# Attention pass: query rows of each group taken from the longest to the shortest, with new lead distances for the relative-position work

A Trainium2 kernel in raw Bass, reviewed for correctness before it was run.

## The reference

~~~python
import numpy as np
import jax
import jax.numpy as jnp
def _softmax(x, axis=-1):
    return jax.nn.softmax(x, axis=axis)
def _gelu(x):
    return jax.nn.gelu(x, approximate=True)
def _silu(x):
    return jax.nn.silu(x)
def _sigmoid(x):
    return jax.nn.sigmoid(x)
def _layernorm(x, axis=-1, eps=1e-05):
    m = jnp.mean(x, axis=axis, keepdims=True)
    v = jnp.var(x, axis=axis, keepdims=True)
    return (x - m) / jnp.sqrt(v + eps)
def _scatter_add(tgt, idx, src, axis=0):
    return tgt.at[idx].add(src)
def _segment_sum(src, seg, n):
    return jax.ops.segment_sum(src, seg, n)
kernel_name = 'mk_seq_preln_d1_jaxref_r8_ed78f1'
def setup_inputs(seed: int=0):
    np.random.seed(seed)
    _w = jnp.asarray
    def _L0_attn_setup():
        import jax, jax.numpy as jnp
        import numpy as np
        N_HEAD = 16
        key = jax.random.key(seed)
        ks = jax.random.split(key, 5)
        B, T, C = (4, 128, 128)
        d = C // N_HEAD
        x = jax.random.normal(ks[0], (B, T, C), dtype=jnp.float32)
        w_attn = jax.random.normal(ks[1], (C, 3 * C), dtype=jnp.float32) * 0.02
        w_proj = jax.random.normal(ks[2], (C, C), dtype=jnp.float32) * 0.02
        embk = 0.02 * jax.random.normal(ks[3], (T, d), dtype=jnp.float32)
        embv = 0.02 * jax.random.normal(ks[4], (T, d), dtype=jnp.float32)
        return {'x': x, 'w_attn': w_attn, 'w_proj': w_proj, 'embk': embk, 'embv': embv}
    _L0_attn_in = _L0_attn_setup()
    def _L0_ffn_setup():
        import jax, jax.numpy as jnp
        import numpy as np
        DIM = 128
        INTER = 128
        N_EXPERTS = 8
        TOPK = 2
        N_SHARED = 2
        key = jax.random.key(seed)
        ks = jax.random.split(key, 10)
        s = 0.02
        return {'x': jax.random.normal(ks[0], (4, 256, DIM), dtype=jnp.float32), 'gate_w': jax.random.normal(ks[1], (N_EXPERTS, DIM), dtype=jnp.float32) * s, 'gate_bias': jax.random.normal(ks[2], (N_EXPERTS,), dtype=jnp.float32) * s, 'w1': jax.random.normal(ks[3], (N_EXPERTS, INTER, DIM), dtype=jnp.float32) * s, 'w3': jax.random.normal(ks[4], (N_EXPERTS, INTER, DIM), dtype=jnp.float32) * s, 'w2': jax.random.normal(ks[5], (N_EXPERTS, DIM, INTER), dtype=jnp.float32) * s, 'sw1': jax.random.normal(ks[6], (N_SHARED * INTER, DIM), dtype=jnp.float32) * s, 'sw3': jax.random.normal(ks[7], (N_SHARED * INTER, DIM), dtype=jnp.float32) * s, 'sw2': jax.random.normal(ks[8], (DIM, N_SHARED * INTER), dtype=jnp.float32) * s}
    _L0_ffn_in = _L0_ffn_setup()
    _d = {'L0_attn_x': _L0_attn_in['x'], 'L0_attn_w_attn': _L0_attn_in['w_attn'], 'L0_attn_w_proj': _L0_attn_in['w_proj'], 'L0_attn_embk': _L0_attn_in['embk'], 'L0_attn_embv': _L0_attn_in['embv'], 'L0_ffn_gate_w': _L0_ffn_in['gate_w'], 'L0_ffn_gate_bias': _L0_ffn_in['gate_bias'], 'L0_ffn_w1': _L0_ffn_in['w1'], 'L0_ffn_w3': _L0_ffn_in['w3'], 'L0_ffn_w2': _L0_ffn_in['w2'], 'L0_ffn_sw1': _L0_ffn_in['sw1'], 'L0_ffn_sw3': _L0_ffn_in['sw3'], 'L0_ffn_sw2': _L0_ffn_in['sw2']}
    _x0 = _d['L0_attn_x']
    _d['L0_attn_x'] = jax.random.normal(jax.random.fold_in(jax.random.key(seed), 1), (8, 512, 128), dtype=_x0.dtype)
    del _x0
    return _d
def reference(L0_attn_x, L0_attn_w_attn, L0_attn_w_proj, L0_attn_embk, L0_attn_embv, L0_ffn_gate_w, L0_ffn_gate_bias, L0_ffn_w1, L0_ffn_w3, L0_ffn_w2, L0_ffn_sw1, L0_ffn_sw3, L0_ffn_sw2):
    def _L0_attn_ref(x, w_attn, w_proj, embk, embv):
        import jax, jax.numpy as jnp
        import numpy as np
        N_HEAD = 16
        B, T, C = x.shape
        H = N_HEAD
        d = C // H
        qkv = x @ w_attn
        q, k, v = jnp.split(qkv, 3, axis=2)
        q = q.reshape(B, T, H, d).transpose(0, 2, 1, 3)
        k = k.reshape(B, T, H, d).transpose(0, 2, 1, 3)
        v = v.reshape(B, T, H, d).transpose(0, 2, 1, 3)
        idx = jnp.arange(T)
        rel = jnp.tril(idx[:, None] - idx[None, :])
        rk = embk[rel]
        rv = embv[rel]
        scale = 1.0 / np.sqrt(d).astype(np.float32)
        att = jnp.einsum('bhtd,bhsd->bhts', q, k) * scale + jnp.einsum('bhtd,tsd->bhts', q, rk)
        causal = idx[None, :] <= idx[:, None]
        att = jnp.where(causal[None, None], att, -jnp.inf)
        att = jax.nn.softmax(att, axis=-1)
        y = jnp.einsum('bhts,bhsd->bhtd', att, v) + jnp.einsum('bhts,tsd->bhtd', att, rv)
        y = y.transpose(0, 2, 1, 3).reshape(B, T, C)
        return y @ w_proj
    def _L0_ffn_ref(x, gate_w, gate_bias, w1, w3, w2, sw1, sw3, sw2):
        import jax, jax.numpy as jnp
        import numpy as np
        DIM = 128
        INTER = 128
        N_EXPERTS = 8
        TOPK = 2
        N_SHARED = 2
        shape = x.shape
        xt = x.reshape(-1, shape[-1])
        scores = jax.nn.softmax((xt @ gate_w.T).astype(jnp.float32), axis=-1)
        _, idx = jax.lax.top_k(scores + gate_bias, TOPK)
        weights = jnp.take_along_axis(scores, idx, axis=1).astype(x.dtype)
        y = jnp.zeros_like(xt)
        for e in range(N_EXPERTS):
            gate_e = jnp.sum(jnp.where(idx == e, weights, 0.0), axis=1)
            h = jax.nn.silu(xt @ w1[e].T) * (xt @ w3[e].T)
            y = y + gate_e[:, None] * (h @ w2[e].T)
        z = jax.nn.silu(xt @ sw1.T) * (xt @ sw3.T) @ sw2.T
        return (y + z).reshape(shape)
    x = L0_attn_x
    x = x + _L0_attn_ref(_layernorm(x, axis=-1), L0_attn_w_attn, L0_attn_w_proj, L0_attn_embk, L0_attn_embv)
    x = x + _L0_ffn_ref(_layernorm(x, axis=-1), L0_ffn_gate_w, L0_ffn_gate_bias, L0_ffn_w1, L0_ffn_w3, L0_ffn_w2, L0_ffn_sw1, L0_ffn_sw3, L0_ffn_sw2)
    return x
_drawn_inputs = setup_inputs
def setup_inputs(seed=0):
    import zlib
    import numpy as np
    out = dict(_drawn_inputs(seed))
    spreads = {}
    factors = {'L0_attn_w_attn': 8.0,
     'L0_attn_w_proj': 8.0,
     'L0_attn_embk': 8.0,
     'L0_attn_embv': 8.0,
     'L0_ffn_gate_w': 8.0,
     'L0_ffn_gate_bias': 8.0,
     'L0_ffn_w1': 8.0,
     'L0_ffn_w3': 8.0,
     'L0_ffn_w2': 8.0,
     'L0_ffn_sw1': 6.881,
     'L0_ffn_sw3': 6.836,
     'L0_ffn_sw2': 6.84}
    for name, (base, spread) in spreads.items():
        noise = np.random.default_rng([zlib.crc32(name.encode()), seed]).standard_normal(out[name].shape)
        drawn = base * np.exp(spread * noise) if base else spread * noise
        out[name] = jnp.asarray(drawn.astype(out[name].dtype))
    for name, factor in factors.items():
        out[name] = (out[name] * factor).astype(out[name].dtype)
    return out
~~~

## The kernel before

This version passed the check below.

Parts that the change does not touch are left out, as marked.

~~~python
from contextlib import ExitStack
import numpy as np
import concourse.bass as bass
from concourse import mybir
F32 = mybir.dt.float32
BF16 = mybir.dt.bfloat16
ALU = mybir.AluOpType
ACT = mybir.ActivationFunctionType
AX = mybir.AxisListType
P = 128
B, T, C = 8, 512, 128
H, D = 16, 8
NI = T // P
NREL = 128
TILES = B * NI
SCALE = 1.0 / np.sqrt(np.float32(D))
EPS = 1e-5
BIG = 1e30
GB = 2
G = B // GB
NH = GB * H
QUADS = NH // 4
Q_PART = [0, 0, 1, 1, 2, 0]
K_PART = [0, 1, 0, 1, 0, 2]
NPART = len(Q_PART)
KR = D * NPART
VD = D + 1
E = 8
TOPK = 2
NSH = 2
CH = 512
GI = G * NI
NQ = GI * QUADS
NEAR = 5
RSLOTS = 5
WSLOTS = 8
PROBS = 5
MINS = 32
MISC = 3
HEADS_OF = [4, 2, 1, 1]
UNITS = [(q, w) for q in range(NQ) for w in range(4 // HEADS_OF[q // QUADS % NI])]
NU = len(UNITS)
FIRST = [UNITS.index((q, 0)) for q in range(NQ)] + [NU]
def row(q):
    return q // QUADS % NI
def last(q):
    return FIRST[q + 1] - 1
def heads_before(m):
    return sum(HEADS_OF[row(q)] for q, w in UNITS[:m])
HEADS_BEFORE = [heads_before(m) for m in range(NU + 1)]
def rel_slots():
    at = []
    for q in range(NQ):
        ahead = 5 if row(q) == 0 else 6
        at.append(max(0, FIRST[q] - ahead, *at[-1:]))
    return at
REL_SLOT = rel_slots()
RVN = 4
AV_LAG = 5
RV_TAIL = (7, 8, 9, 10)
def rv_slot(e, c):
    if e + 1 < GI:
        return last(QUADS * (e + 1) + (3 if row(QUADS * (e + 1)) == 0 else 1) + c) + AV_LAG
    return NU - 1 + RV_TAIL[c]
SLOTS = rv_slot(GI - 1, RVN - 1) + 14
def schedule():
    due = []
    for q in range(NQ):
        due.append((REL_SLOT[q], 1, ("rel", q)))
        due.append((last(q) + AV_LAG, 0, ("av", q)))
    for e in range(GI):
        for c in range(RVN):
            due.append((rv_slot(e, c), 2, ("rv", e, c)))
        for n, op in enumerate((("yt", e, 0), ("yt", e, 1), ("yb", e), ("pj", e))):
            due.append((rv_slot(e, RVN - 1) + (2, 3, 5, 7)[n], 3, op))
    due.sort(key=lambda d: d[:2])
    ops = [[] for m in range(SLOTS)]
    bank, before, holder = {}, {}, [None] * MISC
    free = [0] * MISC
    late = {}
    for m in range(SLOTS):
        for item in [d for d in due if d[0] <= m]:
            slot, rank, (kind, *what) = item
            line = "post" if rank == 3 else kind
            if late.get(line) == m or (kind == "rel" and m and any(op[0] == "rel" for op in ops[m])):
                continue
            use, hold = (kind, *what), 1 if kind in ("rel", "yb") else 2
            if kind == "av":
                use, hold = ("av", what[0] // 4), (last(what[0] + 3) + AV_LAG - m + 2 if what[0] % 4 == 0 else 0)
            if kind == "rv":
                use, hold = ("rv", what[0]), (rv_slot(what[0], RVN - 1) - m + 2 if what[1] == 0 else 0)
            if use not in bank:
                n = min(range(MISC), key=lambda k: (free[k], k))
                if free[n] > m and m:
                    late[line] = m
                    continue
                bank[use] = n
                if holder[n] is not None:
                    before[use] = holder[n]
                holder[n], free[n] = use, m + hold
            ops[m].append((kind, *what))
            due.remove(item)
    assert not due
    return ops, bank, before
OPS, BANK, BEFORE = schedule()
SLOT_OF = {op: m for m in range(SLOTS) for op in OPS[m]}
REL_AT = [SLOT_OF["rel", q] for q in range(NQ)]
READ_AT = [max(REL_AT[q] + 3, FIRST[max(q - NEAR + 1, 0)]) if REL_AT[q] else 0 for q in range(NQ)]
def on_act(m):
    q, w = UNITS[m]
    return row(q) > 0 and w % 2 == 1
COPIES = {flag: [0] + [sum(on_act(n) == flag for n in range(m + 1)) for m in range(NU)] for flag in (True, False)}
def wait(engine, signal, n):
    if n > 0:
        engine.wait_ge(signal, n)
def qkv_part(nc, t, x, w_attn, w_proj, e_k, e_k127, e_k127h, e_v, e_v127, part_of_row, qk_rows, v_dram, w_slots):
    with ExitStack() as ctx:
        sb = lambda name, shape, dt: ctx.enter_context(nc.sbuf_tensor(name, shape, dt))
        sem = lambda name: ctx.enter_context(nc.semaphore(name))
        ps = lambda name, shape: ctx.enter_context(nc.psum_tensor(name, shape, F32))
        GT = GB * NI
        w_sb = sb("w_attn_sb", [P, 3 * C], F32)
        xs = sb("xs", [P, TILES, C], F32)
        sq = sb("sq", [P, GT, C], F32)
        stat = sb("stat", [P, 5, TILES], F32)
        rstd = sb("rstd", [P, TILES], F32)
        xnT = sb("xnT", [P, 2, GT * P], F32)
        parts = sb("parts", [P, 2, 2, 3, GT * P], BF16)
        k32 = sb("k32", [P, 2, GT * P], F32)
        rest = sb("rest", [P, 2, 2, GT * P], F32)
        vg = sb("vg", [P, 2, GT, H, VD], F32)
        ek = sb("ek", [KR, NREL], F32)
        ekr = sb("ekr", [KR, 2, NREL], F32)
        ekp = sb("ekp", [KR, 3, NREL], BF16)
        k127 = sb("k127", [KR, 1], F32)
        k127h = sb("k127h", [P, 1], F32)
        nk127h = sb("nk127h", [P, 1], F32)
        eps = sb("eps", [P, 1], F32)
        v127 = sb("v127", [P, C], F32)
        rowsel = sb("rowsel", [KR, 3], F32)
        xT_ps = ps("xT_ps", [P, 2, 512])
        q_ps = ps("q_ps", [P, 2, 512])
        k_ps = ps("k_ps", [P, 2, 512])
        v_ps = ps("v_ps", [P, 2, 512])
        w_in = sem("w_in")
        vec_in = sem("vec_in")
        tab_in = sem("tab_in")
        wp_in = sem("wp_in")
        bias_done = sem("bias_done")
        id_done = sem("id_done")
        x_in = [sem(f"x_in{g}") for g in range(G)]
        sum_done = sem("sum_done")
        xc_done = sem("xc_done")
        sq_done = sem("sq_done")
        ssq_done = sem("ssq_done")
        sd_done = sem("sd_done")
        rstd_done = sem("rstd_done")
        xn_done = sem("xn_done")
        xT_ready = sem("xT_ready")
        xnT_done = sem("xnT_done")
        q_ready = sem("q_ready")
        k_ready = sem("k_ready")
        v_ready = sem("v_ready")
        p1_done = sem("p1_done")
        k32_done = sem("k32_done")
        rest_done = sem("rest_done")
        p2_done = sem("p2_done")
        p3_done = sem("p3_done")
        vg_done = sem("vg_done")
        out_done = [sem(f"out_done{n}") for n in range(2)]
        tab = sem("tab")
# ... lines 172 to 175 left out
        NOUT = 2 * NPART + 1
# ... lines 177 to 298 left out
        def _(dve):
# ... lines 300 to 356 left out
                nc.vector.scalar_tensor_tensor(out=t["te"][0:KR, :], in0=ekp[:, 2, :], scalar=rowsel[:, 2:3],
                                               in1=ekr[:, 1, :], op0=ALU.mult, op1=ALU.add).then_inc(tab, 1)
            nc.vector.memset(eps[:, :], EPS)
            dve.wait_ge(vec_in, 16 * 2)
            nc.vector.tensor_scalar(nk127h[:, :], k127h[:, :], -1.0, None, ALU.mult).then_inc(bias_done, 1)
            stats(0)
            for g in range(G):
                if g + 1 < G:
                    stats(g + 1)
                else:
                    tables()
                split(g)
def attention_part(nc, t, x, qk_rows, v_dram, w_slots, x1_dram):
    with ExitStack() as ctx:
        sb = lambda name, shape, dt: ctx.enter_context(nc.sbuf_tensor(name, shape, dt))
        ps = lambda name, shape: ctx.enter_context(nc.psum_tensor(name, shape, F32))
        sem = lambda name: ctx.enter_context(nc.semaphore(name))
        ident, te, tv, wp, qkb, near = t["ident"], t["te"], t["tv"], t["wp"], t["qkb"], t["near"]
        vb = sb("vb", [P, 2, GB * NI, H * VD], F32)
        xr = sb("xr", [P, 2, GB, C], F32)
        relS = sb("relS", [P, RSLOTS, 2, P, 2], F32)
        nmin = sb("nmin", [P, MINS], F32)
        prob = sb("prob", [P, PROBS, T], F32)
        pT = sb("pT", [P, 2, 4, T], F32)
        ptmp = sb("ptmp", [P, 4, P], F32)
        pcT = sb("pcT", [P, 2, P, NH], F32)
        y = sb("y", [P, 2, GB, T], F32)
        rvn = sb("rvn", [P, NH, D], F32)
        rden = sb("rden", [P, 2, 4, 4], F32)
        ysum = sb("ysum", [P, 2, H, D], F32)
        yn = sb("yn", [P, GB, C], F32)
        ynT = sb("ynT", [P, GB, P], F32)
        x1 = sb("x1", [P, 2, GB, C], F32)
        qk_ps = ps("qk_ps", [P, 3, 512])
        tp_ps = ps("tp_ps", [P, 2, 512])
        misc_ps = ps("misc_ps", [P, MISC, 512])
        qkb_in = [sem(f"qkb_in{n}") for n in range(QUADS)]
        v_in = [sem(f"v_in{n}") for n in range(2)]
        xr_in = [sem(f"xr_in{n}") for n in range(2)]
        x1_out = [sem(f"x1_out{n}") for n in range(2)]
        w_out = [sem(f"w_out{n}") for n in range(WSLOTS)]
        near_in = [sem(f"near_in{n}") for n in range(NEAR)]
        rel_ready = sem("rel_ready")
        rel_done = sem("rel_done")
        qk_ready = sem("qk_ready")
        min_done = sem("min_done")
        exp_done = sem("exp_done")
        tp_ready = sem("tp_ready")
        pTa_done = sem("pTa_done")
        pTv_done = sem("pTv_done")
        ptmp_done = sem("ptmp_done")
        pc_done = sem("pc_done")
        av_done = sem("av_done")
        av_copied = sem("av_copied")
        rv_ready = sem("rv_ready")
        rvn_done = sem("rvn_done")
        yt_ready = sem("yt_ready")
        rden_done = sem("rden_done")
        ysum_done = sem("ysum_done")
        yn_done = sem("yn_done")
        yb_ready = sem("yb_ready")
        ynT_done = sem("ynT_done")
        pj_ready = sem("pj_ready")
        x1_done = sem("x1_done")
        x_tiles = x.rearrange("b (i p) c -> p b i c", p=P)
        x1_tiles = x1_dram.rearrange("b (i p) c -> p b i c", p=P)
        def wait_copied(engine, m):
            wait(engine, pTa_done, COPIES[True][m + 1])
            wait(engine, pTv_done, COPIES[False][m + 1])
        READ = {
            "rel": lambda q: (rel_done, q + 1),
            "av": lambda n: (av_copied, n + 1),
            "rv": lambda e: (rvn_done, e + 1),
            "yt": lambda e, b: (ysum_done, GB * e + b + 1),
            "yb": lambda e: (ynT_done, e + 1),
            "pj": lambda e: (x1_done, e + 1),
        }
        def take(pe, *use):
            if use in BEFORE:
                kind, *what = BEFORE[use]
                pe.wait_ge(*READ[kind](*what))
            return misc_ps[:, BANK[use], :]
        def misc(*use):
            return misc_ps[:, BANK[use], :]
        with nc.Block() as block:
            @block.sync
            def _(sp):
                def load_qk(g, u):
                    if g:
                        sp.wait_ge(qk_ready, last(GI // G * QUADS * (g - 1) + QUADS * (NI - 1) + u) + 1)
                    b, h = divmod(4 * u, H)
                    src = qk_rows[:, :, h:h + 4, g * GB + b, :, :].rearrange("r d h k t -> (r d) h (k t)")
                    dst = qkb[0:KR, 4 * u:4 * u + 4, :, :].rearrange("p h k t -> p h (k t)")
                    sp.dma_start(dst, src).then_inc(qkb_in[u], 16)
                def load_v(g):
                    if g >= 2:
                        sp.wait_ge(av_done, NI * QUADS * (g - 1))
                    sp.dma_start(vb[:, g % 2, :, :], v_dram[:, g * GB * NI:(g + 1) * GB * NI, :]).then_inc(v_in[g % 2], 16)
                def put_rel(q):
                    k = q % WSLOTS
                    sp.wait_ge(rel_done, q + 1)
                    if q >= WSLOTS:
                        sp.wait_ge(near_in[(q - WSLOTS) % NEAR], 16 * ((q - WSLOTS) // NEAR + 1))
                    whole = w_slots[k]
                    pitch = 4 * P * 2
                    dst = bass.AP(whole.tensor, whole.offset + 2, [[pitch + 2, P], [2 * P * 2, 2], [1, 2 * P]])
                    sp.dma_start(dst, relS[:, q % RSLOTS, :, :, :].rearrange("p a j h -> p a (j h)")).then_inc(w_out[k], 16)
                def get_near(q):
                    k = q % WSLOTS
                    c = P if row(q) == 0 else 0
                    sp.wait_ge(w_out[k], 16 * (q // WSLOTS + 1))
                    if q >= NEAR:
                        sp.wait_ge(min_done, HEADS_BEFORE[FIRST[q - NEAR + 1]])
                    sp.dma_start(near[:, q % NEAR, :, 2 * P + c:4 * P, :].rearrange("p a c h -> p a (c h)"),
                                 w_slots[k][:, :, c:2 * P, :].rearrange("p a c h -> p a (c h)")
                                 ).then_inc(near_in[q % NEAR], 16)
                def load_residual(e):
                    g, i = divmod(e, NI)
                    wait(sp, x1_done, e - 1)
                    sp.dma_start(xr[:, e % 2, :, :], x_tiles[:, g * GB:(g + 1) * GB, i, :]).then_inc(xr_in[e % 2], 16)
                def store(e):
                    g, i = divmod(e, NI)
                    sp.wait_ge(x1_done, e + 1)
                    sp.dma_start(x1_tiles[:, g * GB:(g + 1) * GB, i, :], x1[:, e % 2, :, :]).then_inc(x1_out[e % 2], 16)
                for u in range(3):
                    load_qk(0, u)
                for m in range(SLOTS):
                    for q in range(NQ):
                        if READ_AT[q] == m > 0:
                            get_near(q)
                    for q in range(NQ):
                        if REL_AT[q] == m:
                            put_rel(q)
                        if REL_AT[q] == m == 0:
                            if q + 3 < QUADS:
                                load_qk(0, q + 3)
                            if q:
                                get_near(q - 1)
                    if m == 0:
                        get_near(REL_AT.count(0) - 1)
                        for u in range(REL_AT.count(0) + 2, QUADS):
                            load_qk(0, u)
                        load_v(0)
                    for q in range(NQ):
                        if m == last(q) + 1 and row(q) == NI - 1 and q // QUADS // NI + 1 < G:
                            load_qk(q // QUADS // NI + 1, q % QUADS)
                        if m == last(q) + 8 and q % (NI * QUADS) == 0 and q // QUADS // NI + 1 < G:
                            load_v(q // QUADS // NI + 1)
                    for e in range(GI):
                        if m == SLOT_OF["yt", e, 0]:
                            load_residual(e)
                        if m == SLOT_OF["pj", e] + 3:
                            store(e)
                assert SLOT_OF["pj", GI - 1] + 3 < SLOTS
                for n in range(2):
                    sp.wait_ge(x1_out[n], 16 * GI // 2)
            @block.gpsimd
            def _(pool):
                def near_probs(q):
                    e, u = divmod(q, QUADS)
                    i = row(q)
                    wait_copied(pool, last(q))
                    if u == 0 and e >= 2:
                        pool.wait_ge(rv_ready, RVN * (e - 1))
                    dst = pcT[:, e % 2, :, 4 * u:4 * u + 4].rearrange("p t h -> p h t")
                    if i == 0:
                        nc.gpsimd.tensor_copy(dst, pT[:, q % 2, :, 0:P]).then_inc(pc_done, 1)
                        return
                    near_q = q - QUADS * (e // NI + 1)
                    wait(pool, pc_done, q)
                    nc.gpsimd.affine_select(out=ptmp[:, :, :], in_=pT[:, q % 2, :, (i - 1) * P:i * P],
                                            compare_op=ALU.is_gt, fill=0.0, base=0, pattern=[[0, 4], [-1, P]],
                                            channel_multiplier=1).then_inc(ptmp_done, 1)
                    pool.wait_ge(ptmp_done, near_q + 1)
                    nc.gpsimd.tensor_tensor(dst, ptmp[:, :, :], pT[:, q % 2, :, i * P:(i + 1) * P],
                                            ALU.add).then_inc(pc_done, 1)
                for q in range(NQ):
                    near_probs(q)
            @block.tensor
            def _(pe):
                def rel(q):
                    e, u = divmod(q, QUADS)
                    i = row(q)
                    if i == 0:
                        pe.wait_ge(qkb_in[u], 16 * (e // NI + 1))
                    bank = take(pe, "rel", q)
                    for h in range(4):
                        ins = nc.tensor.matmul(bank[:, h * P:(h + 1) * P], qkb[:, 4 * u + h, 0, i * P:(i + 1) * P],
                                               te[:, :], start=True, stop=True)
                    ins.then_inc(rel_ready, 1)
                def qk(m):
                    q, w = UNITS[m]
                    i, u = row(q), q % QUADS
                    wide = (i + 1) * P
                    wait(pe, exp_done, m - 2)
                    for h in range(HEADS_OF[i]):
                        n = 4 * u + HEADS_OF[i] * w + h
                        ins = nc.tensor.matmul(qk_ps[:, m % 3, h * wide:(h + 1) * wide],
                                               qkb[:, n, 0, i * P:(i + 1) * P], qkb[:, n, 1, 0:wide],
                                               start=True, stop=True)
                    ins.then_inc(qk_ready, 1)
                def tp(m):
                    q, w = UNITS[m]
                    i = row(q)
                    if m >= 2:
                        wait_copied(pe, m - 2)
                    pe.wait_ge(exp_done, m + 1)
                    for n in range(HEADS_OF[i] * (i + 1)):
                        ins = nc.tensor.transpose(tp_ps[:, m % 2, n * P:(n + 1) * P],
                                                  prob[:, m % PROBS, n * P:(n + 1) * P], ident[:, :])
                    ins.then_inc(tp_ready, 1)
                def av(q):
                    e, u = divmod(q, QUADS)
                    g, i = divmod(e, NI)
                    b, a = divmod(u, 4)
                    if a == 0:
                        take(pe, "av", q // 4)
                    if i == 0 and u == 0:
                        pe.wait_ge(v_in[g % 2], 16 * (g // 2 + 1))
                    bank = misc("av", q // 4)
                    wait_copied(pe, last(q))
                    for j in range(i + 1):
                        for h in range(4):
                            n = 4 * a + h
                            ins = nc.tensor.matmul(bank[32 * h:32 * h + VD, a * P:(a + 1) * P],
                                                   vb[:, g % 2, b * NI + j, n * VD:(n + 1) * VD],
                                                   pT[:, q % 2, h, j * P:(j + 1) * P],
                                                   start=(a == 0 and j == 0), stop=(a == 3 and j == i),
                                                   skip_group_check=True)
                    ins.then_inc(av_done, 1)
                def rv(e, c):
                    if c == 0:
                        pe.wait_ge(pc_done, QUADS * (e + 1))
                        take(pe, "rv", e)
                    bank = misc("rv", e)
                    lot = 32 // RVN
                    for a in range(lot * c, lot * (c + 1)):
                        for tq in range(4):
                            tau = 32 * tq + a
                            ins = nc.tensor.matmul(bank[32 * tq:32 * tq + NH, a * D:(a + 1) * D], pcT[:, e % 2, tau, :],
                                                   tv[:, tau, :], start=True, stop=True)
                    ins.then_inc(rv_ready, 1)
                def yt(e, b):
                    pe.wait_ge(av_copied, GB * e + b + 1)
                    bank = take(pe, "yt", e, b)
                    for u in range(4):
                        ins = nc.tensor.transpose(bank[:, u * P:(u + 1) * P], y[:, e % 2, b, u * P:(u + 1) * P],
                                                  ident[:, :])
                    ins.then_inc(yt_ready, 1)
                def yb(e):
                    pe.wait_ge(yn_done, GB * (e + 1))
                    bank = take(pe, "yb", e)
                    for b in range(GB):
                        ins = nc.tensor.transpose(bank[:, b * P:(b + 1) * P], yn[:, b, :], ident[:, :])
                    ins.then_inc(yb_ready, 1)
                def pj(e):
                    pe.wait_ge(ynT_done, e + 1)
                    bank = take(pe, "pj", e)
                    for b in range(GB):
                        ins = nc.tensor.matmul(bank[:, b * C:(b + 1) * C], ynT[:, b, :], wp[:, :], start=True, stop=True)
                    ins.then_inc(pj_ready, 1)
                do = {"rel": rel, "av": av, "rv": rv, "yt": yt, "yb": yb, "pj": pj}
                for kind, *what in OPS[0]:
                    do[kind](*what)
                for m in range(SLOTS):
                    if m < NU:
                        qk(m)
                    if 0 <= m - 3 < NU:
                        tp(m - 3)
                    for kind, *what in OPS[m] if m else []:
                        do[kind](*what)
            @block.scalar
            def _(act):
                def rel_copy(q):
                    act.wait_ge(rel_ready, q + 1)
                    if q >= RSLOTS:
                        k = q - RSLOTS
                        act.wait_ge(w_out[k % WSLOTS], 16 * (k // WSLOTS + 1))
                    nc.scalar.activation(relS[:, q % RSLOTS, :, :, :].rearrange("p a j h -> p a h j"),
                                         misc("rel", q).rearrange("p (a h j) -> p a h j", a=2, h=2),
                                         ACT.Copy).then_inc(rel_done, 1)
                def pT_copy(m):
                    q, w = UNITS[m]
                    i = row(q)
                    n, wide = HEADS_OF[i], (i + 1) * P
                    act.wait_ge(tp_ready, m + 1)
                    wait(act, av_done, q - 1)
                    wait(act, pc_done, q - 1)
                    nc.scalar.activation(pT[:, q % 2, n * w:n * (w + 1), 0:wide],
                                         tp_ps[:, m % 2, 0:n * wide].rearrange("p (h s) -> p h s", h=n),
                                         ACT.Copy).then_inc(pTa_done, 1)
                def exp(m):
                    i = row(UNITS[m][0])
                    wide = (i + 1) * P
                    wait(act, tp_ready, m - PROBS + 1)
                    act.wait_ge(min_done, HEADS_BEFORE[m + 1])
                    for h in range(HEADS_OF[i]):
                        k = HEADS_BEFORE[m] + h
                        ins = nc.scalar.activation(prob[:, m % PROBS, h * wide:(h + 1) * wide],
                                                   qk_ps[:, m % 3, h * wide:(h + 1) * wide], ACT.Exp,
                                                   bias=nmin[:, k % MINS:k % MINS + 1], scale=-1.0)
                    ins.then_inc(exp_done, 1)
                def av_copy(n):
                    e, b = divmod(n, GB)
                    act.wait_ge(av_done, 4 * n + 4)
                    if e >= 2:
                        act.wait_ge(yt_ready, n - 2 * GB + 1)
                    nc.scalar.activation(y[:, e % 2, b, :], misc("av", n), ACT.Copy).then_inc(av_copied, 1)
                def turned_copy(e):
                    act.wait_ge(yb_ready, e + 1)
                    wait(act, pj_ready, e)
                    nc.scalar.activation(ynT[:, :, :], misc("yb", e)[:, 0:GB * P].rearrange("p (b t) -> p b t", b=GB),
                                         ACT.Copy).then_inc(ynT_done, 1)
                for kind, q in OPS[0]:
                    rel_copy(q)
                for m in range(SLOTS):
                    if 0 <= m - 4 < NU and on_act(m - 4):
                        pT_copy(m - 4)
                    if m < NU:
                        exp(m)
                    for kind, *what in OPS[m] if m else []:
                        if kind == "rel":
                            rel_copy(*what)
                        if kind == "av" and what[0] % 4 == 3:
                            av_copy(what[0] // 4)
                        if kind == "yb":
                            turned_copy(*what)
            @block.vector
            def _(dve):
                def pT_copy(m):
                    q, w = UNITS[m]
                    i = row(q)
                    n, wide = HEADS_OF[i], (i + 1) * P
                    dve.wait_ge(tp_ready, m + 1)
                    wait(dve, av_done, q - 1)
# ... lines 692 to 695 left out
                def scores_min(m):
                    q, w = UNITS[m]
                    i = row(q)
                    wide = (i + 1) * P
                    dve.wait_ge(qk_ready, m + 1)
                    if w == 0:
                        dve.wait_ge(near_in[q % NEAR], 16 * (q // NEAR + 1))
                    for h in range(HEADS_OF[i]):
                        k = HEADS_BEFORE[m] + h
                        a, r = divmod(HEADS_OF[i] * w + h, 2)
                        scores = qk_ps[:, m % 3, h * wide:(h + 1) * wide]
                        nc.vector.tensor_tensor_reduce(out=scores, in0=scores, in1=near[:, q % NEAR, a, 4 * P - wide:4 * P, r],
# ... lines 708 to 737 left out
                for m in range(SLOTS):
                    if 0 <= m - 4 < NU and not on_act(m - 4):
                        pT_copy(m - 4)
                    if m < NU:
                        scores_min(m)
                    for kind, *what in OPS[m - 1] if m else []:
                        if kind == "rv" and what[1] == RVN - 1:
                            near_values(what[0])
                        if kind == "yt":
# ... lines 747 to 749 left out
def expert_part(nc, t, x1_dram, gate_w, gate_bias, w1, w3, w2, out):
    NM = NSH + E
    with ExitStack() as ctx:
        sb = lambda name, shape, dt: ctx.enter_context(nc.sbuf_tensor(name, shape, dt))
        signals = []
        def sem(name):
            signals.append(ctx.enter_context(nc.semaphore(name)))
            return signals[-1]
        ps = lambda name, shape: ctx.enter_context(nc.psum_tensor(name, shape, F32))
        CT = CH // P
        NG = 4
        LT = TILES // NG
        TURNS = 2
        CHUNKS = TILES // CT // TURNS
        NY = E + 1
        AC = 1 + CT * E
# ... lines 766 to 794 left out
        w_in = ctx.enter_context(nc.semaphore("w2_in"))
        x1_in = [ctx.enter_context(nc.semaphore(f"x1_in{n}")) for n in range(NG)]
        order_done = ctx.enter_context(nc.semaphore("order_done"))
        sum_done = ctx.enter_context(nc.semaphore("sum2_done"))
        mean_done = ctx.enter_context(nc.semaphore("mean2_done"))
        xc_done = ctx.enter_context(nc.semaphore("xc2_done"))
        ssq_done = ctx.enter_context(nc.semaphore("ssq2_done"))
        var_done = ctx.enter_context(nc.semaphore("var2_done"))
        sd_done = ctx.enter_context(nc.semaphore("sd2_done"))
        rstd_done = ctx.enter_context(nc.semaphore("rstd2_done"))
# ... lines 805 to 821 left out
        def additions(k):
            return AC * (k // NY) + 1 + CT * (k % NY) if k >= 0 else 0
        def held(c):
            return (c - 1) % 2
        def scales(dve, at, j, buf):
            wait(dve, xn_done, j - 1)
# ... lines 828 to 854 left out
        NCHAIN = 2 + 3 + 5 * TOPK + TOPK - 1 + 1
        wide = lambda r: red[:, r, :].unsqueeze(2).to_broadcast([P, CT, E])
        rows = lambda v: v[:, :].unsqueeze(1).to_broadcast([P, CT, E])
        def chained(dve, j, first):
            step = [NCHAIN * j + first]
            def then(ins):
                step[0] += 1
                ins.then_inc(chain, 1)
                dve.wait_ge(chain, step[0])
            return then
        def gates_shift(dve, j):
            then = chained(dve, j, 0)
# ... lines 867 to 953 left out
        with nc.Fori(0, TURNS) as g:
            def following(c):
                return (g * CHUNKS + c + 1) * CT if c + 1 < CHUNKS else ((g + 1) % TURNS) * CHUNKS * CT
            with nc.Block() as block:
                @block.sync
# ... lines 959 to 966 left out
                def _(pe):
# ... lines 968 to 978 left out
                    def product(c, u):
                        k = NY * c + u
                        ms = (0, 1) if u == 0 else (u + 1,)
                        pe.wait_ge(hT_done, NM * c + ms[-1] + 1)
                        wait(pe, acc_done, additions(k - 2))
# ... lines 984 to 989 left out
                    for c in range(CHUNKS):
                        for m in range(NM):
                            hidden(c, m)
                            if m == 0 and c:
                                product(c - 1, NY - 1)
                            if m >= 2:
# ... lines 996 to 1018 left out
                def _(dve):
                    def hidden(c, m):
# ... lines 1021 to 1023 left out
                        if k >= 4:
                            cb, mb = divmod(k - 4, NM)
                            dve.wait_ge(y_ready, NY * cb + max(mb - 1, 0) + 1)
                        nc.vector.tensor_tensor(hT[:, k % 4, :], silu[:, k % 2, :], h3_ps[:, k % 2, :],
                                                ALU.mult).then_inc(hT_done, 1)
                    def add(c, u):
                        k = NY * c + u
                        dve.wait_ge(y_ready, k + 1)
                        if u == 0:
                            wait(dve, out_done[c % 2], 16 * (c // 2))
                            ys = y_ps[:, k % 2, :].rearrange("p (n c) -> p n c", c=C)
                            nc.vector.tensor_tensor(acc[:, c % 2, :, :], ys,
                                                    x1s[:, bass.ds((g * CHUNKS + c) * CT, CT), :],
                                                    ALU.add).then_inc(acc_done, 1)
                            return
                        wait(dve, gates_done, c)
                        for n in range(CT):
                            dve.wait_ge(acc_done, AC * c + 1 + (CT * (u - 2) + n + 1 if u > 1 else 0))
                            nc.vector.scalar_tensor_tensor(out=acc[:, c % 2, n, :],
                                                           in0=y_ps[:, k % 2, n * P:(n + 1) * P],
                                                           scalar=gates[:, held(c), n, u - 1:u], in1=acc[:, c % 2, n, :],
                                                           op0=ALU.mult, op1=ALU.add).then_inc(acc_done, 1)
                    for c in range(CHUNKS):
                        for m in range(NM):
                            if m == 0:
                                scales(dve, following(c), c, c % 2)
                            hidden(c, m)
                            if m == 0 and c:
                                add(c - 1, NY - 1)
                            if m >= 2:
# ... lines 1054 to 1064 left out
def block_kernel(nc, x, w_attn, w_proj, e_k, e_k127, e_k127h, e_v, e_v127, part_of_row, gate_w, gate_bias, w1, w3, w2,
                 out):
    qk_rows = nc.dram_tensor("qk_rows", [NPART, D, H, B, 2, T], BF16, kind="Internal").ap()
    w_slots = nc.dram_tensor("w_slots", [WSLOTS, P, 2, 2 * P, 2], F32, kind="Internal").ap()
    v_dram = nc.dram_tensor("v_dram", [P, TILES, H * VD], F32, kind="Internal").ap()
    x1_dram = nc.dram_tensor("x1_dram", [B, T, C], F32, kind="Internal").ap()
    with ExitStack() as ctx:
        sb = lambda name, shape, dt: ctx.enter_context(nc.sbuf_tensor(name, shape, dt))
# ... lines 1073 to 1081 left out
def kernel(**inputs):
# ... lines 1083 to 1090 left out
    arrays = {
# ... lines 1092 to 1094 left out
        "e_k": np.tile(ek[::-1].T, (len(K_PART), 1)),
        "e_k127": np.tile(ek[-1], len(K_PART))[:, None],
        "e_k127h": np.repeat(ek[-1], H)[:, None],
        "e_v": ev[turn],
        "e_v127": np.broadcast_to(np.tile(ev[-1], H), (P, C)),
# ... lines 1100 to 1108 left out
    for name, v in arrays.items():
        v = np.ascontiguousarray(v)
        feed[f"in_{name}"] = v
        args.append(nc.dram_tensor(f"in_{name}", v.shape, mybir.dt.from_np(v.dtype), kind="ExternalInput").ap())
    args.append(nc.dram_tensor("out_0", x.shape, F32, kind="ExternalOutput").ap())
    block_kernel(nc, *args)
    r = run_bass_kernel_spmd(nc, [feed], core_ids=[0])
    return r.results[0]["out_0"]
~~~

## The change

The attention part now walks each batch group's four query rows from row 3 down to row 0. The wide rows therefore come first, and the short ones overlap the change of group. `row()` and `UNITS` carry the reversal, and every place that took the row from `e % NI` now calls `row(q)` or tests for the first or last step of a group. Relative-position products are issued 8 or 10 units ahead, so that their DRAM round trip is hidden in the new order.

~~~diff
--- before.py
+++ after.py
@@ -37,22 +37,22 @@
 PROBS = 5
 MINS = 32
 MISC = 3
 HEADS_OF = [4, 2, 1, 1]
-UNITS = [(q, w) for q in range(NQ) for w in range(4 // HEADS_OF[q // QUADS % NI])]
+UNITS = [(q, w) for q in range(NQ) for w in range(4 // HEADS_OF[NI - 1 - q // QUADS % NI])]
 NU = len(UNITS)
 FIRST = [UNITS.index((q, 0)) for q in range(NQ)] + [NU]
 def row(q):
-    return q // QUADS % NI
+    return NI - 1 - q // QUADS % NI
 def last(q):
     return FIRST[q + 1] - 1
 def heads_before(m):
     return sum(HEADS_OF[row(q)] for q, w in UNITS[:m])
 HEADS_BEFORE = [heads_before(m) for m in range(NU + 1)]
 def rel_slots():
     at = []
     for q in range(NQ):
-        ahead = 5 if row(q) == 0 else 6
+        ahead = 8 if row(q) <= 1 else 10
         at.append(max(0, FIRST[q] - ahead, *at[-1:]))
     return at
 REL_SLOT = rel_slots()
 RVN = 4
@@ -470,13 +470,13 @@
                     sp.dma_start(near[:, q % NEAR, :, 2 * P + c:4 * P, :].rearrange("p a c h -> p a (c h)"),
                                  w_slots[k][:, :, c:2 * P, :].rearrange("p a c h -> p a (c h)")
                                  ).then_inc(near_in[q % NEAR], 16)
                 def load_residual(e):
-                    g, i = divmod(e, NI)
+                    g, i = e // NI, row(QUADS * e)
                     wait(sp, x1_done, e - 1)
                     sp.dma_start(xr[:, e % 2, :, :], x_tiles[:, g * GB:(g + 1) * GB, i, :]).then_inc(xr_in[e % 2], 16)
                 def store(e):
-                    g, i = divmod(e, NI)
+                    g, i = e // NI, row(QUADS * e)
                     sp.wait_ge(x1_done, e + 1)
                     sp.dma_start(x1_tiles[:, g * GB:(g + 1) * GB, i, :], x1[:, e % 2, :, :]).then_inc(x1_out[e % 2], 16)
                 for u in range(3):
                     load_qk(0, u)
@@ -497,9 +497,9 @@
                         for u in range(REL_AT.count(0) + 2, QUADS):
                             load_qk(0, u)
                         load_v(0)
                     for q in range(NQ):
-                        if m == last(q) + 1 and row(q) == NI - 1 and q // QUADS // NI + 1 < G:
+                        if m == last(q) + 1 and row(q) == 0 and q // QUADS // NI + 1 < G:
                             load_qk(q // QUADS // NI + 1, q % QUADS)
                         if m == last(q) + 8 and q % (NI * QUADS) == 0 and q // QUADS // NI + 1 < G:
                             load_v(q // QUADS // NI + 1)
                     for e in range(GI):
@@ -521,9 +521,9 @@
                     dst = pcT[:, e % 2, :, 4 * u:4 * u + 4].rearrange("p t h -> p h t")
                     if i == 0:
                         nc.gpsimd.tensor_copy(dst, pT[:, q % 2, :, 0:P]).then_inc(pc_done, 1)
                         return
-                    near_q = q - QUADS * (e // NI + 1)
+                    near_q = q - QUADS * (e // NI)
                     wait(pool, pc_done, q)
                     nc.gpsimd.affine_select(out=ptmp[:, :, :], in_=pT[:, q % 2, :, (i - 1) * P:i * P],
                                             compare_op=ALU.is_gt, fill=0.0, base=0, pattern=[[0, 4], [-1, P]],
                                             channel_multiplier=1).then_inc(ptmp_done, 1)
@@ -536,9 +536,9 @@
             def _(pe):
                 def rel(q):
                     e, u = divmod(q, QUADS)
                     i = row(q)
-                    if i == 0:
+                    if e % NI == 0:
                         pe.wait_ge(qkb_in[u], 16 * (e // NI + 1))
                     bank = take(pe, "rel", q)
                     for h in range(4):
                         ins = nc.tensor.matmul(bank[:, h * P:(h + 1) * P], qkb[:, 4 * u + h, 0, i * P:(i + 1) * P],
@@ -566,13 +566,13 @@
                                                   prob[:, m % PROBS, n * P:(n + 1) * P], ident[:, :])
                     ins.then_inc(tp_ready, 1)
                 def av(q):
                     e, u = divmod(q, QUADS)
-                    g, i = divmod(e, NI)
+                    g, i = e // NI, row(q)
                     b, a = divmod(u, 4)
                     if a == 0:
                         take(pe, "av", q // 4)
-                    if i == 0 and u == 0:
+                    if e % NI == 0 and u == 0:
                         pe.wait_ge(v_in[g % 2], 16 * (g // 2 + 1))
                     bank = misc("av", q // 4)
                     wait_copied(pe, last(q))
                     for j in range(i + 1):
~~~

## The check

The check is the build for the chip, then a run in the instruction-level simulator with its race detector on. The run must end, and the outputs must be finite and agree with the reference within bounds. The ways it can end:

A. it passes
B. a data race: two accesses to the same memory (SBUF, PSUM or DRAM) that nothing orders, a PSUM bank conflict among them
C. a semaphore race: a wait that different increments can meet, or an increment or clear that is not ordered with a wait and can change what the wait sees
D. deadlock or hang: instructions wait on each other for ever, whether the build finds the cycle, the simulator stops, or the run times out
E. NaN or inf turns up in an output or on the way
F. wrong values: finite, but they differ from the reference by more than the check allows
G. a read of memory that was never written or still holds another tile's data, or an access out of bounds
H. the build refuses the kernel: no space, an operand or instruction that the hardware rules do not allow, or a check of the builder such as low-precision accumulation
I. the chip stops the program with an error

## The review, before the run

**Geometry.** `QUADS` = 8, `NI` = 4, `NQ` = 128. A group now has 32 + 32 + 16 + 8 = 88 units. `FIRST[q]` = 4q for q < 8, `FIRST[24]` = 80 and `FIRST[32]` = 88.

**Found safe**
- `load_residual` and `store` take `i` from `row(QUADS * e)`, so input and output tiles agree.
- `near_q = q - QUADS * (e // NI)` counts earlier quads that are not row 0. The row-0 step now comes last in a group, so the `ptmp_done` target is exact.
- `av` waits for `v_in` when `e % NI == 0`. `load_v(g)` waits for `av_done` of group g-2.
- `near` slots: `get_near` waits for `min_done` of quad q-5. Row 0 loads and reads only the last P columns.
- `w_slots`: `put_rel(q)` waits for `near_in` of q-8. That read comes earlier in SP order, for example `READ_AT[24]` = 75 against `REL_AT[32]` = 80.
- Arithmetic, dtypes and PSUM bank assignment keep their rules. Every `misc_ps` reuse goes through `BEFORE`.

**Least trusted: the start of the SP stream.** With `ahead` = 10, `REL_SLOT` begins 0, 0, 0, 2, 6, so `REL_AT.count(0)` is 3. It was 6 before.

The slot-0 loop runs `load_qk(0, q + 3)` for q = 0, 1, 2, which loads u = 3, 4, 5. The code after it is `for u in range(REL_AT.count(0) + 2, QUADS)`, which loads u = 5, 6, 7. Quad 5 is therefore loaded twice. In the old order the loop gave 3..7 and the range was `range(8, 8)`, which is empty.

Both DMAs write `qkb[0:KR, 20:24, :, :]`. SP waits only on `w_out` between them, in `get_near(1)` and `get_near(2)`, and never on `qkb_in[5]`. The Trainium skill's page on DMA bandwidth and descriptors says that sharing a queue does not order two DMAs' writes; only the completion semaphore does. This is an unordered write against write in SBUF.

The consumer is exposed too. `rel(5)` waits for `qkb_in[5]` ≥ 16, which either load can satisfy, so the PE read is not ordered after the other load. The semaphore then stays 16 too high: group 1's wait for 32 is already met before `load_qk(1, 5)` is issued.

**Second fault: the change of group.** `load_qk(1, 0)` is issued at SP slot `last(24) + 1` = 81.
- `REL_SLOT[31]` is 87 - 8 = 79. `REL_SLOT[32]` is max(78, 79) = 79.
- One rel is allowed per slot, so rel 31 takes slot 79 and rel 32 moves to slot 80.
- At slot 80, `av` group 5 holds one bank until 86. The `rv` bank and the rel bank are both free at 80, so rel 32 gets a bank and `REL_AT[32]` = 80.

PE at slot 80 runs `pe.wait_ge(qkb_in[u], 16 * (e // NI + 1))`, which needs 32 on `qkb_in[0]`. SP at slot 80 is in `put_rel(32)`, waiting for `rel_done` ≥ 33. That needs the ACT copy of the same PE product. The load that PE needs sits behind `put_rel(32)` in SP order, so the three engines wait in a ring. In the old order the load stood at slot 60 and the rel at about 83.

**Which shows first.** The double load happens in the first slots of attention, and the ring closes only at unit 80. A detector that checks each access as it runs stops on the overlapping `qkb` writes. If it defers its findings to the end of the run, the hang shows instead. If it treats one queue's DMAs as ordered, the ambiguous `qkb_in[5]` wait is the next candidate.

Chances: A 2%, B 47%, C 14%, D 32%, E 1%, F 2%, G 1%, H 1%, I 0%.

Forecast: B

## The result

The version failed with a data race.

~~~text
RaceCondition: Single-core race (core 0)
WRITE(qkb) without proper synchronization with prior op WRITE(qkb) that updates qkb_in5 to 16, but this WRITE only waited on qkb_in5 >= 0. Both are SDMA packets (numbered per (queue, engine) ring, over the whole run, in the order their producers registered them): prior is packets on HWDGE queue of SP (qSPDynamicHW) engines 0,1,2,3,4,5,6,7,8,9,10,11,12,13,14,15 (#81 on engine 0); current is packets on HWDGE queue of SP (qSPDynamicHW) engines 0,1,2,3,4,5,6,7,8,9,10,11,12,13,14,15 (#84 on engine 0): same ring (engine 0), but no packet from #81 up to (not including) #84 carries DMB or WB, and a bi [cut]
Prior Instruction I-498 :  SP DMACopy out=[dt.bfloat16@qkb_set+20480:[[32768, 48], [1024, 4], [1, 1024]]] in=[dt.bfloat16@qk_rows_set+33792:[[131072, 48], [8192, 4], [1, 1024]]] queue=qSPDynamicHW mode=Copy oob_is_err=True cce_op=AluOpType.bypass single_packet=False ant_dge_precooked=True  update:S[qkb_in5]+=16
Current Instruction I-503 :  SP DMACopy out=[dt.bfloat16@qkb_set+20480:[[32768, 48], [1024, 4], [1, 1024]]] in=[dt.bfloat16@qk_rows_set+33792:[[131072, 48], [8192, 4], [1, 1024]]] queue=qSPDynamicHW mode=Copy oob_is_err=True cce_op=AluOpType.bypass single_packet=False ant_dge_precooked=True  update:S[qkb_in5]+=16
~~~

## The repair

A later version passed the same check. Against the failing version:

~~~diff
--- before.py
+++ after.py
@@ -46,19 +46,20 @@
 def last(q):
     return FIRST[q + 1] - 1
 def heads_before(m):
     return sum(HEADS_OF[row(q)] for q, w in UNITS[:m])
 HEADS_BEFORE = [heads_before(m) for m in range(NU + 1)]
 def rel_slots():
     at = []
     for q in range(NQ):
         ahead = 8 if row(q) <= 1 else 10
-        at.append(max(0, FIRST[q] - ahead, *at[-1:]))
+        reload = last(q - QUADS) + 4 if q // QUADS % NI == 0 and q >= QUADS else 0
+        at.append(max(reload, FIRST[q] - ahead, *at[-1:]))
     return at
 REL_SLOT = rel_slots()
 RVN = 4
 AV_LAG = 5
 RV_TAIL = (7, 8, 9, 10)
 def rv_slot(e, c):
     if e + 1 < GI:
         return last(QUADS * (e + 1) + (3 if row(QUADS * (e + 1)) == 0 else 1) + c) + AV_LAG
     return NU - 1 + RV_TAIL[c]
@@ -488,19 +489,19 @@
                         if REL_AT[q] == m:
                             put_rel(q)
                         if REL_AT[q] == m == 0:
                             if q + 3 < QUADS:
                                 load_qk(0, q + 3)
                             if q:
                                 get_near(q - 1)
                     if m == 0:
                         get_near(REL_AT.count(0) - 1)
-                        for u in range(REL_AT.count(0) + 2, QUADS):
+                        for u in range(REL_AT.count(0) + 3, QUADS):
                             load_qk(0, u)
                         load_v(0)
                     for q in range(NQ):
                         if m == last(q) + 1 and row(q) == 0 and q // QUADS // NI + 1 < G:
                             load_qk(q // QUADS // NI + 1, q % QUADS)
                         if m == last(q) + 8 and q % (NI * QUADS) == 0 and q // QUADS // NI + 1 < G:
                             load_v(q // QUADS // NI + 1)
                     for e in range(GI):
                         if m == SLOT_OF["yt", e, 0]:
~~~

## Which parts matter

Each of these was run through the same check:

- only the part of the repair at lines 55 to 55 (from `at.append(max(0, FIRST[q] - ahead, *at[-1:]))`) of the failing version: failed with a data race, as before
- only the part of the repair at lines 497 to 497 (from `for u in range(REL_AT.count(0) + 2, QUADS):`) of the failing version: deadlocked ("DeadlockException: Deadlock detected! / simulate(): machine quiescent with 5 timeline(s) still parked — deadlock: /   core 0 I-10396: parked on SemWait { wait: SyncWait { sync_type: semaphore, id: 161, ant_name: Some("rel_ready"), wait_mode: sem_ge_imm, wait_value: Some(33), wait_reg: None }, receive_overhead_ns: 4 }")

## Why

**The double load.** `row()` now gives row 3 to the first eight quads. `HEADS_OF[3]` is 1, so each of them has four units and `FIRST[q]` is 4q. With `ahead = 8 if row(q) <= 1 else 10`, `REL_SLOT` starts 0, 0, 0, 2, 6. `REL_AT.count(0)` is therefore 3.

In slot 0 the SP loop calls `load_qk(0, q + 3)` for q = 0, 1, 2, which loads u = 3, 4, 5. Then `for u in range(REL_AT.count(0) + 2, QUADS):` loads u = 5, 6, 7. Quad 5 is loaded twice.

The start bound was already one too low before the change. The count was then 6, the loop had loaded 3 to 7, and `range(8, 8)` was empty. Changing `ahead` and the row order exposed it.

**The message.** One `qkb` quad is 4 × 1024 elements per partition, so the offset 20480 in both instructions is u = 5. Both read the same `qk_rows` slice. Between them SP calls `get_near(1)` and `get_near(2)`, which wait on `w_out` and never on `qkb_in[5]`. Hence "this WRITE only waited on qkb_in5 >= 0", while the earlier load takes that semaphore to 16. Sharing a ring did not satisfy the detector.

**The repair of this fault.** Line 497 becomes `range(REL_AT.count(0) + 3, QUADS)`, which loads 6 and 7. Each quad is then loaded once. This is a cure: the second write is gone, and the extra 16 on `qkb_in[5]` goes with it. The run with only the other part still failed with a data race as before, so the `reload` lines do nothing for it.

**The fault behind it.** With only line 497 repaired, the kernel deadlocked on "rel_ready" at 33. By the schedule, rel 31 takes slot 79 and rel 32 takes slot 80.

- In SP order, `put_rel(32)` stands in slot 80. `load_qk(1, 0)` stands after it, in slot `last(24) + 1` = 81.
- PE in `rel(32)` waits for 32 on `qkb_in[0]`, which that later load supplies.
- ACT in `rel_copy(32)` waits for `rel_ready` at 33, which PE supplies.
- SP in `put_rel(32)` waits for `rel_done` at 33, which ACT supplies.

The repair's `reload = last(q - QUADS) + 4` puts rel 32 at slot 84 or later, after SP has reached the load in slot 81. By the same count rel 33 fell in slot 82 with its own load, where `put_rel` comes first. The formula covers it as well.

Both parts are needed to pass. Only the change to line 497 concerns the reported race.

**Not settled.** The deadlock message prints only one of five parked timelines. The PE and SP waits are read from the code. No run shows a value changed by the extra 16 on `qkb_in[5]`.

## On a chip

The overlapping writes carry the same bytes from the same `qk_rows` slice, so the overlap by itself should not change a value, although the Trainium skill's page on DMA bandwidth and descriptors says that two DMAs on one queue are not ordered without the completion semaphore. The waits are another matter: increments from both loads could make up the 16 that `rel(5)` waits for while part of quad 5 has not landed. The extra 16 on `qkb_in[5]` could let group 1's wait for 32 pass before its load has landed, but the ring of waits, which this version also contains, would hang a chip before that, at rel 32. The count rests on the code and on the two increments in the race message, the ring on the code and on the deadlocked run; no chip run is shown.

## The review in hindsight

The review was right in letter and in place. The deciding step was to recompute `REL_AT.count(0)` under the new `ahead` values, although the change leaves the line that uses it as it was. It then listed both sets of loads: "which loads u = 3, 4, 5. The code after it is `for u in range(REL_AT.count(0) + 2, QUADS)`, which loads u = 5, 6, 7." It closed the escape by noting that SP waits only on `w_out` between the two.

It also found the second fault, with rel 32 at slot 80 and its load at slot 81. The run with only line 497 repaired ended in a deadlock with the `rel_ready` target 33 that this ring implies. Putting the race first because it occurs in slot 0 was borne out.

One thing is missing. The two loads copy identical bytes, so the overlap by itself is mild. The harm it can do lies in `qkb_in[5]`: increments from both loads can together meet the wait of `rel(5)`, and the count stays 16 too high, which the review does state.

## What to carry to other kernels

When a change alters a schedule's order or lead distances, recompute every count derived from it, including on lines the change leaves alone. A bound that is off by one can hide behind an empty range until the count shrinks. For each operation moved earlier, find the load that feeds it in the issuing engine's own order, and check that nothing ahead of that load waits on the moved operation. Two DMAs on one queue that write the same bytes are not ordered by the queue; a wait on the first one's completion semaphore before the second is issued orders them.
